# A change to a kernel

A Trainium2 kernel in raw Bass. Each change is traced through the code before it is run; then its result is given, and at the end why.

## The inputs

From the reference program:

~~~python
kernel_name = 'mk_flamingo_gated_d2_seqx_r2_3e72f8'
~~~

The reference program's inputs, by name, type and shape:

~~~text
x: float32 [2, 2048, 512]
ctx_1024: float32 [2, 154, 512]
mask_BxSxS2_ik0: int32 [2, 2048, 154]
g_xattn: float32 [2]
g_ffn: float32 [2]
L0_xattn_wq_w: float32 [512, 512]
L0_xattn_wk_w: float32 [512, 512]
L0_xattn_wv_w: float32 [512, 512]
L0_xattn_dense_w: float32 [512, 512]
L0_xattn_wq_b: float32 [512]
L0_xattn_wk_b: float32 [512]
L0_xattn_wv_b: float32 [512]
L0_xattn_dense_b: float32 [512]
L0_ffn_W1: float32 [512, 2048]
L0_ffn_b1: float32 [2048]
L0_ffn_W2: float32 [2048, 512]
L0_ffn_b2: float32 [512]
L1_xattn_Wq: float32 [512, 512]
L1_xattn_bq: float32 [512]
L1_xattn_Wk: float32 [512, 512]
L1_xattn_bk: float32 [512]
L1_xattn_Wv: float32 [512, 512]
L1_xattn_bv: float32 [512]
L1_xattn_qn_scale: float32 [512]
L1_xattn_qn_bias: float32 [512]
L1_xattn_kn_scale: float32 [512]
L1_xattn_kn_bias: float32 [512]
L1_xattn_vn_scale: float32 [512]
L1_xattn_vn_bias: float32 [512]
L1_xattn_Wo: float32 [512, 512]
L1_xattn_bo: float32 [512]
L1_ffn_w1: float32 [512, 2048]
L1_ffn_b1: float32 [2048]
L1_ffn_w2: float32 [2048, 512]
L1_ffn_b2: float32 [512]
~~~

## The kernel

This version passes the check below. Parts that the changes do not touch are left out, as marked.

~~~python
import concourse.bass as bass
from concourse import mybir
from concourse.alu_op_type import AluOpType as ALU
from contextlib import ExitStack
from dataclasses import dataclass
import math
import numpy as np
DT = mybir.dt
F32, F32R, BF16, F16, I32 = DT.float32, DT.float32r, DT.bfloat16, DT.float16, DT.int32
ACT = mybir.ActivationFunctionType
AX = mybir.AxisListType
B, S, D = 2, 2048, 512
KEYS, HEADS, DH = 154, 16, 32
INNER = 2048
P = 128
KT = D // P
MT = INNER // P
GH = P // DH
CHUNK = 512
QT = CHUNK // P
CPB = S // CHUNK
NCH = B * CPB
TAIL = KEYS - P
SLOT = 32
KPAD = P + SLOT
# ... lines 26 to 33 left out
T2, T8 = 2048, 8192
EARLY = 8 * T2
# ... lines 36 to 38 left out
KEYS_AT = 29 * T2
MIDDLE = 42 * T2
LATE = 67 * T2
LAST = 95 * T2
ODD = 103 * T2
def hi_lo_matmul(nc, out, lhs, rhs, first, last):
    passes = ((0, 0), (0, 1), (1, 0))
    for n, (a, b) in enumerate(passes):
        done = nc.tensor.matmul(out, lhs[a], rhs[b], start=first and n == 0,
                                stop=last and n == len(passes) - 1)
    return done
@dataclass
class Keys:
# ... lines 52 to 59 stand in the diff
    def __init__(self, nc, ctx, prefix):
        self.nc, self.ctx, self.prefix, self.sems = nc, ctx, prefix, []
# ... lines 62 to 75 left out
    def at(self, name, offset, shape, dt=F32):
        with ExitStack() as skip:
            if offset:
                skip.enter_context(self.nc.sbuf_tensor(f"{self.prefix}_{name}_skip", [P, offset // 4], F32))
            return skip.enter_context(self.nc.sbuf_tensor(f"{self.prefix}_{name}", shape, dt))
# ... lines 81 to 88 left out
def constants_phase(nc, ident, ident_bf, gates, ident_dram, gates_dram):
    with ExitStack() as ctx:
# ... lines 91 to 98 left out
        def _(act):
            act.wait_ge(loaded, 32)
            nc.scalar.activation(gates[:, :], gates[:, :], ACT.Tanh).then_inc(cast, 1)
            nc.scalar.activation(ident_bf[:, :], ident[:, :], ACT.Copy).then_inc(cast, 1)
class Front:
# ... lines 104 to 108 left out
        self.hi, self.lo, self.raw = ({x: place.at(f"{x}_{y}", o + T8 * i, [P, KT * D], dt)
                                       for x, o in base.items()}
                                      for i, y, dt in ((0, "hi", F32R), (1, "lo", F32R), (1, "raw", F32)))
# ... lines 112 to 121 left out
    def after(self, name, half=-1):
# ... lines 123 to 128 left out
    def round_hi(self, act, name):
        x = name.rstrip("01")
        act.wait_ge(self.loaded[name], 16)
        for a, b in self.parts[name]:
            self.nc.scalar.activation(self.hi[x][:, a:b], self.raw[x][:, a:b], ACT.Copy).then_inc(self.s_hi, 1)
    def take_lo(self, dve, name):
        x = name.rstrip("01")
        for i, (a, b) in enumerate(self.parts[name]):
            dve.wait_ge(self.s_hi, self.after(name, i))
            self.nc.vector.tensor_tensor(self.lo[x][:, a:b], self.raw[x][:, a:b],
                                         self.hi[x][:, a:b].bitcast(F32), ALU.subtract).then_inc(self.s_lo, 1)
def layer_phase(nc, pre, w, ident, ident_bf, gate, gate_f, norm, place, x_in, front, ahead, src,
                mid, dst):
    with ExitStack() as ctx:
        n = Named(nc, ctx, pre + "lay")
        at = place.at
# ... lines 145 to 152 stand in the diff
        ctx_v = [x[:, :].rearrange("p (b k c) -> p b k c", b=B, k=KT) for x in ctx_v]
        k_nat = at("k_nat", MIDDLE + 21 * T2, [P, 2 * B, D])
        v_nat = at("v_nat", LATE + 6 * T8, [P, B, D])
        kv_rows = at("kv_rows", LATE + 6 * T8 + 2 * T2, [P, 2, D])
        v_rows = at("v_rows", LATE + 3 * T8, [P, 2, D])
        k_all = at("k_all", LATE + 4 * T8, [P, B, KT, KPAD])
        pick_raw = at("pick_raw", MIDDLE + T2, [P, 2 * KT, P])
        qT0 = None if norm else [at(f"qT0_{x}", EARLY + i * T8, [P, KT, CHUNK], F32R)
                                 for i, x in enumerate(("hi", "lo"))]
        if norm:
# ... lines 163 to 173 stand in the diff
        qT1 = [at(f"qT1_{x}", MIDDLE + 5 * T2 + i * T8, [P, KT, CHUNK], F32R)
               for i, x in enumerate(("hi", "lo"))]
        p_main = at("p_main", MIDDLE + 13 * T2, [P, 2, GH, CHUNK])
        p_tail = at("p_tail", MIDDLE + 21 * T2, [P, KT, CHUNK])
        xT = [at(f"xT_{x}", LATE + i * T8, [P, KT, CHUNK], F32R) for i, x in enumerate(("hi", "lo"))]
        cT = xT
        c_sb = at("c_sb", LATE + 2 * T8, [P, 2, KT, CHUNK])
        s_sb = at("s_sb", LATE + 4 * T8, [P, CHUNK])
# ... lines 182 to 210 left out
        hold, gather = small("hold", [P, 1]), small("gather", [P, HEADS])
        q_col = small("q_col", [P, 2, KT])
# ... lines 213 to 220 left out
        bank = [n.ps(f"bank{i}", [P, 512]) for i in range(2)]
        score = n.ps("score", [P, GH + 2, 512])
        values, sums = score[:, GH, :], score[:, GH + 1, :]
# ... lines 224 to 226 left out
        kv_zeroed, kv_ps, kv_bias = n.sem("kv_zeroed"), n.sem("kv_ps"), n.sem("kv_bias")
        kv_st, kv_agg, kv_eps, kv_rs = (n.sem(s) for s in ("kv_st", "kv_agg", "kv_eps", "kv_rs"))
        k_col_done, k_norm, kT_ps, k_out = (n.sem(s) for s in ("k_col_done", "k_norm", "kT_ps", "k_out"))
        k_hi, bd_done, k_lo = n.sem("k_hi"), n.sem("bd_done"), n.sem("k_lo")
        v_scaled, v_ready, v_placed = n.sem("v_scaled"), n.sem("v_ready"), n.sem("v_placed")
# ... lines 232 to 238 left out
        q_ps, q_hi, q_lo = n.sem("q_ps"), n.sem("q_hi"), n.sem("q_lo")
        q_row, q_st, q_agg, q_eps, q_rs, q_norm = (n.sem(s) for s in
                                                   ("q_row", "q_st", "q_agg", "q_eps", "q_rs", "q_norm"))
        qT_ps, q_filled = n.sem("qT_ps"), n.sem("q_filled")
# ... lines 243 to 248 left out
        score_ps, exp_done = n.sem("score_ps"), n.sem("exp_done")
# ... lines 250 to 270 left out
        qT_of = lambda it: qT1 if norm or it % 2 else qT0
# ... lines 272 to 276 left out
        SEED0 = 4
        N_SEED = NM - SEED0
# ... lines 279 to 284 stand in the diff
                           (keys.v_main if u % 2 == 0 else v_nat)[:, (u - 4) // 2, :])
        kT_bank = lambda b, t: score[:, 2 + t // 2, :] if b == 0 else (values if t < 2 else sums)[:, :]
        @block.sync
        def _(sp):
# ... lines 289 to 308 left out
                    sp.dma_start(maskT_in[:, i, :], w["maskT"][it, i]).then_inc(maskT_in_sem[i], 16)
            def load_residual(i):
# ... lines 311 to 317 stand in the diff
                sp.dma_start(x_in[:, :, :], src_v[last]).then_inc(last_loaded, 16)
            def store(i):
# ... lines 320 to 326 left out
            def weights(m):
                if m < 2:
                    sp.wait_ge(q_ps, KT * NCH)
# ... lines 330 to 353 left out
            sp.dma_start(pick_raw[:, :, :], w["pick"]).then_inc(consts_in, 16)
            sp.dma_start(e_main[:, :, :], w["e_main"]).then_inc(consts_in, 16)
            sp.dma_start(e_tail[:, :], w["e_tail"]).then_inc(consts_in, 16)
            sp.dma_start(gather[:, :], w["gather"]).then_inc(consts_in, 16)
            sp.dma_start(gate_bias[:, :], w["bd_rows"]).then_inc(consts_in, 16)
            sp.dma_start(q_col[:, :, :], w["q_col"]).then_inc(consts_in, 16)
# ... lines 360 to 367 left out
            sp.wait_ge(kv_ps, 8)
# ... lines 369 to 415 left out
        def _(pool):
# ... lines 417 to 419 left out
            nc.gpsimd.memset(keys.v_tail[:, :, :, :], 0.0).then_inc(kv_zeroed, 1)
            nc.gpsimd.memset(keys.bd[:, :, :, :, :].bitcast(F32), 0.0).then_inc(kv_zeroed, 1)
# ... lines 422 to 434 left out
            def rstd_of(it, mv_done, eps_done, done, m, r, e):
                pool.wait_ge(mv_done, QT * it + QT)
                nc.gpsimd.tensor_tensor(r[:, :], m[:, :, 1], e, ALU.add).then_inc(eps_done, 1)
# ... lines 438 to 444 left out
            def add_bias(i, rows):
# ... lines 446 to 449 left out
                to = x_in if i == last else xg
                nc.gpsimd.tensor_tensor(to[:, :, :], to[:, :, :],
                                        rows[:, :].unsqueeze(1).broadcast_to([P, QT, D]),
                                        ALU.add).then_inc(xg_done, 1)
            def widen(it, ts):
                pool.wait_ge(recip_done, it + 1)
                for t in ts:
                    if KT * it + t >= RB:
                        pool.wait_ge(rT_ps, KT * it + t - RB + 1)
                    nc.gpsimd.tensor_copy(
                        r_wide[:, t % RB, :, :].rearrange("p q (j d) -> p (q j) d", j=GH),
                        rs[:, t, :, :].rearrange("p q j -> p (q j)").unsqueeze(2)
                        .broadcast_to([P, QT * GH, DH])).then_inc(widened, 1)
# ... lines 463 to 468 left out
            def kv_rstd_of(u):
                pool.wait_ge(kv_agg, u + 1)
                nc.gpsimd.tensor_scalar(kv_rstd[:, u:u + 1], kv_mv[:, u, 1:2], HEAD_LN_EPS, None,
                                        ALU.add).then_inc(kv_eps, 1)
# ... lines 473 to 476 left out
                x_rstd_of(0)
# ... lines 478 to 486 stand in the diff
            x_rstd_of(1)
# ... lines 488 to 523 left out
        def _(act):
# ... lines 525 to 530 left out
            def k_out_of(b):
                if norm:
                    act.wait_ge(k_col_done, 1)
                for t in range(KT):
                    act.wait_ge(kT_ps, b * KT + t // 2 * 2 + 2)
                    src = kT_bank(b, t)[:, (t % 2) * 256:(t % 2) * 256 + KPAD]
                    if norm:
                        nc.scalar.activation(k_all[:, b, t, :], src, ACT.Identity,
                                             scale=k_col[:, 0, t:t + 1],
                                             bias=k_col[:, 1, t:t + 1]).then_inc(k_out, 1)
                    else:
                        nc.scalar.activation(k_all[:, b, t, :], src, ACT.Copy,
                                             scale=float(DH) ** -0.5).then_inc(k_out, 1)
            def k_hi_of(b):
# ... lines 545 to 566 stand in the diff
                for k in ks:
                    act.wait_ge(xT_ps, KT * i + k + 1)
# ... lines 569 to 591 stand in the diff
                    act.wait_ge(c_out, KT * it)
# ... lines 593 to 595 left out
                nc.scalar.activation(max_banks(it, m).rearrange("p a (h k) -> p a h k", h=2),
                                     mask_add[:, m % QT, :].unsqueeze(1).unsqueeze(1)
                                     .broadcast_to([P, 2, 2, KEYS]), ACT.Copy).then_inc(seeded, 1)
# ... lines 599 to 607 left out
            def exps_tail(it):
                for t in range(KT):
                    act.wait_ge(score_ps, NS * it + t + 1)
                    if it:
                        act.wait_ge(p_used, KT * (it - 1) + t + 1)
                    nc.scalar.activation(p_tail[:, t, :], score[:, t, :], ACT.Exp).then_inc(exp_done, 1)
            def exps_main(it, t):
                if KT * it + t >= 2:
                    act.wait_ge(p_used, KT * it + t - 1)
                for j in range(GH):
                    act.wait_ge(score_ps, NS * it + KT + GH * t + j + 1)
                    nc.scalar.activation(p_main[:, t % 2, j, :], score[:, j, :], ACT.Exp)\
                        .then_inc(exp_done, 1)
            def c_evict(it, t):
# ... lines 622 to 624 left out
                nc.scalar.activation(c_sb[:, it % 2, t, :], values[:, :], ACT.Copy).then_inc(c_out, 1)
            def s_evict(it):
                act.wait_ge(p_used, KT * it + KT)
# ... lines 628 to 634 stand in the diff
                    act.wait_ge(q_ps, KT * (it + 2) + KT)
                for t in ts:
                    act.wait_ge(c_normed, KT * it + t + 1)
                    nc.scalar.activation(cT[0][:, t, :], c_sb[:, it % 2, t, :], ACT.Copy)\
                        .then_inc(cT_hi, 1)
            def weights_hi(m):
                for i, ready in enumerate((w1_in, w2_in)):
# ... lines 642 to 644 left out
            def relu_hi(u):
# ... lines 646 to 648 left out
                nc.scalar.activation(full[u % 2][:, :], hid[u % 2][:, :], ACT.Relu,
                                     bias=b1[:, u % MT:u % MT + 1]).then_inc(h_full, 1)
# ... lines 651 to 655 left out
            def gelu_ends(u):
# ... lines 657 to 659 left out
                nc.scalar.activation(grid[u % 2][:, :], full[u % 2][:, :], ACT.Identity,
                                     bias=grid_bias[:, 2:3]).then_inc(gridded, 1)
# ... lines 662 to 666 left out
                nc.scalar.activation(at_grid[u % AB][:, :], grid[u % 2][:, :], ACT.Gelu,
                                     bias=grid_bias[:, 0:1]).then_inc(ends, 1)
                nc.scalar.activation(at_next[u % 2][:, :], grid[u % 2][:, :], ACT.Gelu,
                                     bias=grid_bias[:, 1:2]).then_inc(ends, 1)
            def rounded_hi(u):
                act.wait_ge(added, u + 1)
                nc.scalar.activation(at_grid[u % AB][:, :], at_grid[u % AB][:, :], ACT.Identity,
                                     bias=grid_bias[:, 3:4]).then_inc(rounded, 1)
# ... lines 675 to 677 left out
                nc.scalar.activation(h[0][u % HB][:, :], at_grid[u % AB][:, :], ACT.Identity,
                                     bias=grid_bias[:, 4:5]).then_inc(h_hi, 1)
# ... lines 680 to 691 left out
            if not norm:
                q_front(0, (2,))
            k_bd_of(0, (2, 3))
            if not norm:
                q_front(0, (3,))
# ... lines 697 to 703 stand in the diff
            for it in range(NCH):
# ... lines 705 to 741 left out
                elif not it:
# ... lines 743 to 763 stand in the diff
            if norm:
# ... lines 765 to 803 left out
            if norm:
                rounded_hi(MT * NCH - 1)
                for q in range(QT):
                    act.wait_ge(y_bias, QT * last + q + 1)
                    nc.scalar.activation(y_at[:, q, :], y_at[:, q, :], ACT.Identity,
                                         bias=grid_bias[:, 3:4]).then_inc(y_up, 1)
                    act.wait_ge(y_up, q + 1)
                    nc.scalar.activation(y_at[:, q, :], y_at[:, q, :], ACT.Identity,
                                         bias=grid_bias[:, 4:5]).then_inc(y_round, 1)
        @block.vector
        def _(dve):
# ... lines 815 to 834 left out
            def maskT_front(it):
                for i, to in enumerate((mask_tail[:, :], mask_main[:, it % 2, :])):
                    dve.wait_ge(maskT_in_sem[i], 16 * it + 16)
                    if it and not i:
                        dve.wait_ge(score_ps, NS * (it - 1) + KT)
# ... lines 840 to 844 left out
            def seed_main(it, t):
                dve.wait_ge(maskT_done, 2 * it + 2)
                for j in range(GH - 1):
                    dve.wait_ge(exp_done, NS * it + GH * t + j + 1)
                    nc.vector.tensor_copy(score[:, j, :], mask_main[:, it % 2, :]).then_inc(dve_seeded, 1)
            def xT_front(i, ks=range(KT)):
                to, ps = (xT if i < NCH else xTf), (bank if i <= NCH else tr)
                for k in ks:
                    dve.wait_ge(xT_hi, KT * i + k + 1)
# ... lines 854 to 867 stand in the diff
                    nc.vector.tensor_tensor(qn[:, q, :], bank[q % 2][:, :], q_rows[:, :], ALU.add)\
                        .then_inc(q_row, 1)
                    dve.wait_ge(q_row, QT * it + q + 1)
# ... lines 871 to 876 left out
            def q_norm_apply(it):
                dve.wait_ge(q_rs, it + 1)
                for q in range(QT):
# ... lines 880 to 891 stand in the diff
                heads = max_banks(it if norm else 0, m).rearrange("p a (h k) -> p a h k", h=2)
                to = maxes[:, q, :].rearrange("p (j c) -> p j c", c=DH)[:, :, t]
                nc.vector.tensor_reduce(to, heads, AX.X, ALU.max).then_inc(max_done, 1)
            def c_back(it, ts):
                for t in ts:
# ... lines 897 to 899 left out
                    nc.vector.tensor_tensor(c, c, bank[t % 2][:, :], ALU.mult).then_inc(c_normed, 1)
# ... lines 901 to 903 left out
            def c_mult(it, ts):
                for t in ts:
                    c = c_sb[:, it % 2, t, :]
                    dve.wait_ge(rT_ps, KT * it + t + 1)
                    nc.vector.tensor_tensor(c, c, bank[t % 2][:, :], ALU.mult).then_inc(c_normed, 1)
# ... lines 909 to 911 left out
            def lo_of(it, t):
                dve.wait_ge(cT_hi, KT * it + t + 1)
                nc.vector.tensor_tensor(cT[1][:, t, :], c_sb[:, it % 2, t, :],
                                        cT[0][:, t, :].bitcast(F32), ALU.subtract).then_inc(cT_lo, 1)
# ... lines 916 to 920 left out
            def y_back(it, q):
# ... lines 922 to 924 left out
                to = (x_in if it == last else xg)[:, q, :]
                nc.vector.scalar_tensor_tensor(to, bank[q % 2][:, :], gate, to, ALU.mult, ALU.add).then_inc(y_done, 1)
# ... lines 927 to 944 left out
            def gelu_parts(u):
# ... lines 946 to 951 left out
                nc.vector.tensor_tensor(at_next[s][:, :], at_next[s][:, :], at_grid[u % AB][:, :],
                                        ALU.subtract).then_inc(slope, 1)
# ... lines 954 to 967 left out
            def rounded_lo(u):
                dve.wait_ge(h_hi, u + 1)
                nc.vector.scalar_tensor_tensor(h[1][u % HB][:, :], at_grid[u % AB][:, :], -ROUND_256,
                                               h[0][u % HB][:, :].bitcast(F32), ALU.add,
                                               ALU.subtract).then_inc(h_lo, 1)
            def y_plain(f):
# ... lines 974 to 976 left out
                for q in range(QT):
                    if f == last:
                        dve.wait_ge(h_row, q + 1)
                    nc.vector.scalar_tensor_tensor(xg[:, q, :], score[:, q, :], gate_f, xg[:, q, :],
                                                   ALU.mult, ALU.add).then_inc(yf_done, 1)
# ... lines 982 to 989 left out
            def y_rounded(f, q):
                dve.wait_ge(y_bias, QT * f + q + 1)
                nc.vector.tensor_scalar(y_at[:, q, :], y_at[:, q, :], ROUND_256, ROUND_256, ALU.add,
                                        ALU.subtract).then_inc(y_round, 1)
# ... lines 994 to 996 left out
                nc.vector.scalar_tensor_tensor(xg[:, q, :], y_at[:, q, :], gate_f, xg[:, q, :],
                                               ALU.mult, ALU.add).then_inc(yf_done, 1)
            def kv_evict(u):
# ... lines 1000 to 1003 left out
                dve.wait_ge(kv_ps, u + 1)
# ... lines 1005 to 1011 left out
            def k_normalise(u):
                dve.wait_ge(kv_rs, u + 1)
                nc.vector.tensor_scalar(k_nat[:, u, :], k_nat[:, u, :], kv_mv[:, u, 0:1],
                                        kv_rstd[:, u:u + 1], ALU.subtract, ALU.mult).then_inc(k_norm, 1)
            def v_normalise(i):
# ... lines 1017 to 1019 left out
                nc.vector.scalar_tensor_tensor(kv_to(u), kv_to(u), kv_mv[:, u, 0:1], v_rows[:, 0, :],
                                               ALU.subtract, ALU.mult).then_inc(v_scaled, 1)
                dve.wait_ge(v_scaled, i + 1)
# ... lines 1023 to 1034 stand in the diff
            if given:
                xT_front(0)
# ... lines 1037 to 1054 left out
            if norm:
# ... lines 1056 to 1062 left out
                q_norm_stats(0)
                norm_apply(1)
# ... lines 1065 to 1078 stand in the diff
                if not norm:
                    if m in (4, 8, 12, 15):
# ... lines 1081 to 1090 left out
            for it in range(last):
# ... lines 1092 to 1098 left out
                if norm:
# ... lines 1100 to 1108 left out
                    q_rows_front(it + 1, (2, 3))
                    q_norm_stats(it + 1)
# ... lines 1111 to 1119 stand in the diff
                    c_low(it - 1, (0, 1))
                elif it:
# ... lines 1122 to 1124 left out
                if it and norm:
                    c_low(it - 1, (2, 3))
# ... lines 1127 to 1137 stand in the diff
                    y_back(it - 1, 3)
                else:
# ... lines 1140 to 1220 left out
            if norm:
# ... lines 1222 to 1226 left out
                for q in range(QT + 1):
                    if q < QT:
                        dve.wait_ge(h_row, q + 1)
                        nc.vector.tensor_tensor(y_at[:, q, :], score[:, q, :], out_bias[:, :], ALU.add)\
                            .then_inc(y_bias, 1)
                    if q:
                        dve.wait_ge(y_round, QT * last + q)
                        nc.vector.scalar_tensor_tensor(xg[:, q - 1, :], y_at[:, q - 1, :], gate_f,
                                                       xg[:, q - 1, :], ALU.mult, ALU.add)\
                            .then_inc(yf_done, 1)
            else:
# ... lines 1238 to 1244 stand in the diff
                to = bank if i <= NCH else tr
                for k in ks:
# ... lines 1247 to 1257 left out
                    elif i:
                        pe.wait_ge(q_free, KT * (i - 1) + 3 + k)
# ... lines 1260 to 1265 left out
            def kv_part(u, k):
# ... lines 1267 to 1273 left out
                elif u > 5 and k == 0:
                    pe.wait_ge(q_free, u - 3)
# ... lines 1276 to 1278 left out
                if k == KT - 1:
                    done.then_inc(kv_ps, 1)
            def kT_front(b):
# ... lines 1282 to 1284 left out
                for t in range(KT):
                    to, at = kT_bank(b, t), (t % 2) * 256
                    nc.tensor.transpose(to[:, at:at + P], k_nat[:, 2 * b, t * P:(t + 1) * P], ident[:, :])
                    nc.tensor.transpose(to[:, at + P:at + KPAD],
                                        k_nat[0:SLOT, 2 * b + 1, t * P:(t + 1) * P],
                                        ident[0:SLOT, 0:SLOT]).then_inc(kT_ps, 1)
            def q_front(it, ts):
                if it == 0:
                    pe.wait_ge(s_lo, front.after("wq"))
# ... lines 1294 to 1300 stand in the diff
                        if norm:
                            lhs = [x[:, k, t * P:(t + 1) * P] for x in xT]
                            rhs = [x[:, k * D:(k + 1) * D] for x in wq]
                        else:
                            lhs = [x[:, k * D + t * P:k * D + (t + 1) * P] for x in wq]
                            rhs = [x[:, k, :] for x in xT]
                        done = hi_lo_matmul(nc, bank[t % 2][:, :], lhs, rhs, k == 0, k == KT - 1)
                    done.then_inc(q_ps, 1)
            def qT_front(it, ts):
                pe.wait_ge(q_norm, QT * it + QT)
                for t in ts:
                    if t >= 2:
                        pe.wait_ge(q_filled, KT * it + t - 1)
                    elif it >= 2:
                        pe.wait_ge(c_normed, KT * (it - 2) + t + 3)
                    for q in range(QT):
                        done = nc.tensor.transpose(bank[t % 2][:, q * P:(q + 1) * P],
                                                   qn[:, q, t * P:(t + 1) * P], ident[:, :])
                    done.then_inc(qT_ps, 1)
            def max_of(it, m):
# ... lines 1321 to 1324 left out
                if q == 0:
                    pe.wait_ge(q_hi, KT * it + t + 1)
                if seed:
                    pe.wait_ge(seeded, N_SEED * (it - 1) + m - SEED0 + 1)
                elif m >= 2:
                    pe.wait_ge(max_done, NM * it + m - 1)
                elif it:
                    pe.wait_ge(exp_done, NS * it)
# ... lines 1333 to 1339 stand in the diff
                        nc.tensor.matmul(to, ident_bf[:, :], mask_add[:, q, :].unsqueeze(1)
                                         .broadcast_to([P, 2, KEYS]), start=True, stop=False)
                    done = nc.tensor.matmul(to, qT_of(it)[0][:, t, q * P:(q + 1) * P],
                                            keys.bd[:, b, t, 2 * a:2 * a + 2, :],
                                            start=not norm, stop=True, skip_group_check=seed)
                done.then_inc(max_ps, 1)
            def neg_front(it):
# ... lines 1347 to 1351 left out
                for q in range(QT):
                    done = nc.tensor.transpose(sums[:, q * P:(q + 1) * P], maxes[:, q, :], ident[:, :])
# ... lines 1354 to 1384 stand in the diff
                        if i == 0:
                            if not norm:
# ... lines 1387 to 1391 left out
                        nc.tensor.matmul(score[:, j, :], k2[a][rows[j], b, t, 0:P], q2[c][rows[j], t, :],
                                         start=i == 0 and not norm, stop=False, skip_group_check=norm)
                for j in range(GH):
                    nc.tensor.matmul(score[:, j, :], pick[rows[j], t, :], negT[rows[j], :],
                                     start=False, stop=True, skip_group_check=norm).then_inc(score_ps, 1)
            def values_of(it, t):
                b = it // CPB
                pe.wait_ge(exp_done, NS * it + KT + GH * (t + 1))
                if KT * it + t:
                    pe.wait_ge(c_out, KT * it + t)
# ... lines 1402 to 1408 stand in the diff
                                     start=True, stop=False, skip_group_check=True)
                for j in range(GH):
                    head = GH * t + j
                    done = nc.tensor.matmul(values[DH * j:DH * (j + 1), :],
                                            keys.v_main[:, b, DH * head:DH * (head + 1)],
                                            p_main[:, t % 2, j, :], start=False, stop=True,
                                            skip_group_check=True)
# ... lines 1416 to 1422 left out
                if t == 0:
                    for g in range(KT):
                        done = nc.tensor.matmul(sums[DH * g:DH * (g + 1), :], e_tail[:, :],
                                                p_tail[:, g, :], start=False, stop=False,
                                                skip_group_check=True)
                done.then_inc(p_used, 1)
            def sums_front(it):
# ... lines 1430 to 1432 left out
                for q in range(QT):
                    done = nc.tensor.matmul(sums[:, q * HEADS:(q + 1) * HEADS],
                                            s_sb[:, q * P:(q + 1) * P], gather[:, :],
                                            start=True, stop=True)
                done.then_inc(sT_ps, 1)
            def recips(it, ts):
                for t in ts:
                    pe.wait_ge(widened, KT * it + t + 1)
                    if t < 2 and it == last - 1:
                        pe.wait_ge(h_full, t + 1)
# ... lines 1443 to 1449 stand in the diff
                        pe.wait_ge(c_normed, KT * it + t - 1)
                    for q in range(QT):
                        done = nc.tensor.transpose(bank[t % 2][:, q * P:(q + 1) * P],
# ... lines 1453 to 1455 left out
            def y_back(it, i):
# ... lines 1457 to 1463 left out
                elif k == 0 and norm and it + 2 < NCH:
                    pe.wait_ge(q_filled, KT * (it + 2) + q + 3)
# ... lines 1466 to 1605 left out
def flamingo_kernel(nc, d, out):
    with ExitStack() as ctx:
        sb = lambda name, shape, dt=F32: ctx.enter_context(nc.sbuf_tensor(name, shape, dt))
        ident, ident_bf = sb("ident", [P, P]), sb("ident_bf", [P, P], BF16)
        gates = sb("gates", [P, 4])
        streams = [nc.dram_tensor(f"stream{i}", [B * S, D], F32).ap() for i in range(3)]
# ... lines 1612 to 1620 left out
        for layer in range(2):
            pre = f"l{layer}_"
            to = streams[2] if layer == 0 else out
# ... lines 1624 to 1627 left out
def kernel(**inputs):
# ... lines 1629 to 1647 left out
    for j in range(GH):
        maskT[:, 0, SLOT * j:SLOT * j + TAIL] = mt[:, P:]
    d["maskT"] = maskT
    pick = np.zeros((P, 2 * KT, P), f32)
    e_main = np.zeros((P, KT, DH), f32)
    e_tail = np.zeros((P, DH), f32)
    gather = np.zeros((P, HEADS), f32)
# ... lines 1655 to 1666 stand in the diff
    for layer, names in enumerate((("wq_w", "wk_w", "wv_w", "dense_w", "wq_b", "wk_b", "wv_b", "dense_b"),
# ... lines 1668 to 1693 left out
~~~

## The check

Each version is built for the chip and then run in the instruction-level simulator with its race detector on. The run must end, and the outputs must be finite and agree with the reference within bounds. A version can fail by a data race, a semaphore race, a deadlock, NaN or inf, wrong values, a read of memory that it has not written, or a refusal by the build. The simulator fills memory that was never written with NaN and refuses most reads of bytes that still belong to an earlier tile.

## Change 1, to the kernel above

~~~diff
--- before.py
+++ after.py
@@ -52,8 +52,7 @@
     hi: object
     lo: object
     bd: object
-    tail_hi: object
-    tail_lo: object
+    tail: object
     v_main: object
     v_tail: object
 class Named:
@@ -145,8 +144,7 @@
         keys = Keys(at("k_hi", KEYS_AT, [P, B, KT, KPAD], F32R),
                     at("k_lo", KEYS_AT + 5120, [P, B, KT, KPAD], F32R),
                     at("k_bd", BD_AT, [P, B, KT, GH, KEYS], F32R),
-                    at("k_tail_hi", KEYS_AT + 10240, [P, B, KT, GH, SLOT], F32R),
-                    at("k_tail_lo", KEYS_AT + 14336, [P, B, KT, GH, SLOT], F32R),
+                    at("k_tail", KEYS_AT + 10240, [P, B, KT, SLOT]),
                     at("v_main", KEYS_AT + 18432, [P, B, D]),
                     at("v_tail", KEYS_AT + 22528, [P, B, KT, P]))
         ctx_v, wk_s, wv_s, wq, wd = (front.pair(x) for x in ("ctx", "wk", "wv", "wq", "wd"))
@@ -163,11 +161,12 @@
             qn = at("qn", EARLY, [P, QT, D])
             mask_main = at("mask_main", EARLY + 4 * T2, [P, 2, CHUNK], BF16)
             mask_tail = at("mask_tail", MIDDLE + 4 * T2, [P, CHUNK], BF16)
-            q_raw = at("q_raw", MIDDLE + 5 * T2 + T8, [P, KT, CHUNK])
             q_rows = at("q_rows", EARLY + 6 * T2, [P, D])
             maskT_in = at("maskT_in", EARLY + 7 * T2, [P, 2, CHUNK], I32)
             mask_in = at("mask_in", MASKS, [P, QT, KEYS], I32)
             mask_add = at("mask_add", MASKS + 2464, [P, QT, KEYS], BF16)
+        q_at = [KEYS_AT + 11264 + T2 * t for t in range(3)] + [EARLY + (5 if norm else 8) * T2]
+        q32 = [at(f"q32_{t}", o, [P, CHUNK]) for t, o in enumerate(q_at)]
         maxes = at("maxes", MIDDLE, [P, QT, P])
         pick = at("pick", MIDDLE + T2, [P, 2 * KT, P], F32R)
         negT = at("negT", MIDDLE + 3 * T2, [P, CHUNK], F32R)
@@ -279,6 +278,11 @@
         pair_of = lambda it, m: m % 2 if it == 0 or m < SEED0 else (m - 2) % 3
         pair_before = lambda m: m - 3 if m > SEED0 else None
         max_banks = lambda it, m: score[:, 2 * pair_of(it, m):2 * pair_of(it, m) + 2, 0:2 * KEYS]
+        group_of = lambda t, j: (t + j) % GH
+        V_RUNS = [(c, a, n) for c, runs in enumerate((((0, 1), (224, 3)), ((32, 2), (352, 1), (448, 1)),
+                                                      ((64, 3), (480, 1)), ((96, 4),))) for a, n in runs]
+        V_COPIES = len(V_RUNS)
+        v_tail_flat = keys.v_tail[:, :, :, :].rearrange("p b t c -> p b (t c)")
         own_rows = [slice(DH * j, DH * (j + 1)) for j in range(GH)]
         kv_bank = lambda u: score[:, u, :] if u < 4 else (values, sums, bank[0], bank[1])[u - 4][:, :]
         kv_to = lambda u: (k_nat[:, u, :] if u < 4 else
@@ -311,7 +315,7 @@
                 if i:
                     sp.wait_ge(stored, 16 * (i if i != NCH else last))
                 else:
-                    sp.wait_ge(v_placed, GH * B)
+                    sp.wait_ge(v_placed, V_COPIES * B)
                 sp.dma_start(xg[:, :, :], src_v[i] if i < NCH else mid_v[i - NCH]).then_inc(xg_loaded, 16)
             def load_last_residual():
                 sp.wait_ge(xT_ps, KT * (NCH + 1))
@@ -478,9 +482,6 @@
             if norm:
                 for u in range(4):
                     kv_rstd_of(u)
-            pool.wait_ge(kv_ps, 4)
-            nc.gpsimd.memset(keys.tail_hi[:, :, :, :, :].bitcast(F32), 0.0).then_inc(kv_zeroed, 1)
-            nc.gpsimd.memset(keys.tail_lo[:, :, :, :, :].bitcast(F32), 0.0).then_inc(kv_zeroed, 1)
             pool.wait_ge(consts_in, n_consts)
             nc.gpsimd.tensor_scalar(gate_bias[:, :], gate_bias[:, :], gate, None, ALU.mult)\
                 .then_inc(gate_bias_done, 1)
@@ -545,22 +546,28 @@
                 act.wait_ge(k_out, KT * b + KT)
                 nc.scalar.activation(keys.hi[:, b, :, :], k_all[:, b, :, :], ACT.Copy).then_inc(k_hi, 1)
             def k_bd_of(b, js):
-                act.wait_ge(kv_zeroed, 4)
+                act.wait_ge(kv_zeroed, 2)
                 act.wait_ge(k_out, KT * b + KT)
+                if js[0] == 0:
+                    nc.scalar.activation(keys.tail[:, b, :, :], k_all[:, b, :, P:KPAD], ACT.Copy)\
+                        .then_inc(bd_done, 1)
                 for j in js:
                     nc.scalar.activation(keys.bd[own_rows[j], b, :, j, :], k_all[own_rows[j], b, :, 0:KEYS],
                                          ACT.Copy).then_inc(bd_done, 1)
-                    nc.scalar.activation(keys.tail_hi[own_rows[j], b, :, j, :],
-                                         k_all[own_rows[j], b, :, P:KPAD], ACT.Copy).then_inc(bd_done, 1)
             def v_tail_of(b):
                 if norm:
                     act.wait_ge(v_ready, 2 * b + 2)
                 else:
                     act.wait_ge(kv_bias, 4 + 2 * b + 2)
-                for j in range(GH):
-                    v = v_nat[own_rows[j], b, :].rearrange("p (t g d) -> p t g d", t=KT, g=GH)
-                    nc.scalar.activation(keys.v_tail[own_rows[j], b, :, DH * j:DH * (j + 1)], v[:, :, j, :],
-                                         ACT.Copy).then_inc(v_placed, 1)
+                for c, at_col, runs in V_RUNS:
+                    if runs == 1:
+                        to, v = (x[own_rows[c], at_col:at_col + DH] for x in
+                                 (v_tail_flat[:, b, :], v_nat[:, b, :]))
+                    else:
+                        to, v = (x[own_rows[c], at_col:at_col + 96 * runs]
+                                 .rearrange("p (n s) -> p n s", s=96)[:, :, 0:DH]
+                                 for x in (v_tail_flat[:, b, :], v_nat[:, b, :]))
+                    nc.scalar.activation(to, v, ACT.Copy).then_inc(v_placed, 1)
             def xT_front(i, ks):
                 if i > NCH:
                     act.wait_ge(h_ps, MT * (i - NCH))
@@ -569,23 +576,18 @@
                     nc.scalar.activation((xT if i < NCH else xTf)[0][:, k, :],
                                          (bank if i <= NCH else tr)[k % 2][:, :], ACT.Copy)\
                         .then_inc(xT_hi, 1)
+            def q_fill(it, t):
+                act.wait_ge(qT_ps if norm else q_ps, KT * it + t + 1)
+                nc.scalar.activation(q32[t][:, :], bank[t % 2][:, :], ACT.Identity,
+                                     scale=q_col[:, 0, t:t + 1], bias=q_col[:, 1, t:t + 1])\
+                    .then_inc(q_filled, 1)
+            def q_hi_of(it, t):
+                act.wait_ge(q_filled, KT * it + t + 1)
+                nc.scalar.activation(qT_of(it)[0][:, t, :], q32[t][:, :], ACT.Copy).then_inc(q_hi, 1)
             def q_front(it, ts):
                 for t in ts:
-                    act.wait_ge(q_ps, KT * it + t + 1)
-                    nc.scalar.activation(qT_of(it)[0][:, t, :], bank[t % 2][:, :], ACT.Identity,
-                                         bias=q_col[:, 1, t:t + 1]).then_inc(q_hi, 1)
-            def q_raw_norm(it, t):
-                act.wait_ge(qT_ps, KT * it + t + 1)
-                nc.scalar.activation(q_raw[:, t, :], bank[t % 2][:, :], ACT.Identity,
-                                     scale=q_col[:, 0, t:t + 1], bias=q_col[:, 1, t:t + 1])\
-                    .then_inc(q_filled, 1)
-            def q_hi_norm(it, t):
-                act.wait_ge(q_filled, KT * it + t + 1)
-                nc.scalar.activation(qT1[0][:, t, :], q_raw[:, t, :], ACT.Copy).then_inc(q_hi, 1)
-            def q_front_norm(it, ts):
-                for t in ts:
-                    q_raw_norm(it, t)
-                    q_hi_norm(it, t)
+                    q_fill(it, t)
+                    q_hi_of(it, t)
             def seed_max(it, m):
                 if m == SEED0:
                     act.wait_ge(mask_done, it + 1)
@@ -628,7 +630,7 @@
                 if it:
                     act.wait_ge(sT_ps, it)
                 else:
-                    act.wait_ge(k_lo, (GH + 1) * B)
+                    act.wait_ge(k_lo, B)
                 nc.scalar.activation(s_sb[:, :], sums[:, :], ACT.Copy).then_inc(s_out, 1)
             def cT_back(it, ts):
                 if norm and it + 2 < NCH:
@@ -697,7 +699,7 @@
             k_hi_of(0)
             if norm:
                 act.wait_ge(zeroed, n_zero)
-                q_front_norm(0, range(KT))
+                q_front(0, range(KT))
             k_hi_of(1)
             k_bd_of(1, range(GH))
             act.wait_ge(pick_done, 2)
@@ -743,21 +745,21 @@
                     front.round_hi(act, "wd")
                 c_evict(it, 2)
                 if more and norm:
-                    q_front_norm(it + 1, (0,))
+                    q_front(it + 1, (0,))
                 if it:
                     cT_back(it - 1, (2, 3))
                 if more and norm:
-                    q_front_norm(it + 1, (1,))
+                    q_front(it + 1, (1,))
                 c_evict(it, 3)
                 if more and norm:
-                    q_raw_norm(it + 1, 2)
-                    q_raw_norm(it + 1, 3)
+                    q_fill(it + 1, 2)
+                    q_fill(it + 1, 3)
                 s_evict(it)
                 if more and norm:
                     for m in range(SEED0, NM):
                         seed_max(it + 1, m)
                         if m in (SEED0 + 1, SEED0 + 2):
-                            q_hi_norm(it + 1, m - SEED0 + 1)
+                            q_hi_of(it + 1, m - SEED0 + 1)
                 if it == last - 1:
                     weights_hi(0)
                     weights_hi(1)
@@ -854,14 +856,12 @@
                     nc.vector.tensor_tensor(to[1][:, k, :], ps[k % 2][:, :],
                                             to[0][:, k, :].bitcast(F32), ALU.subtract)\
                         .then_inc(xT_lo, 1)
-            def q_front(it, ts):
+            def q_low(it, ts):
                 for t in ts:
                     hi, lo = qT_of(it)
                     dve.wait_ge(q_hi, KT * it + t + 1)
-                    nc.vector.scalar_tensor_tensor(lo[:, t, :], bank[t % 2][:, :],
-                                                   q_col[:, 1, t:t + 1],
-                                                   hi[:, t, :].bitcast(F32), ALU.add,
-                                                   ALU.subtract).then_inc(q_lo, 1)
+                    nc.vector.tensor_tensor(lo[:, t, :], q32[t][:, :], hi[:, t, :].bitcast(F32),
+                                            ALU.subtract).then_inc(q_lo, 1)
             def q_rows_front(it, qs):
                 for q in qs:
                     dve.wait_ge(q_ps, QT * it + q + 1)
@@ -880,12 +880,6 @@
                     nc.vector.tensor_scalar(qn[:, q, :], qn[:, q, :], q_mv[:, q, 0:1],
                                             q_rstd[:, q:q + 1], ALU.subtract, ALU.mult)\
                         .then_inc(q_norm, 1)
-            def qT_front(it, ts):
-                for t in ts:
-                    dve.wait_ge(q_hi, KT * it + t + 1)
-                    nc.vector.tensor_tensor(qT1[1][:, t, :], q_raw[:, t, :],
-                                            qT1[0][:, t, :].bitcast(F32), ALU.subtract)\
-                        .then_inc(q_lo, 1)
             def max_of(it, m):
                 t, q = m // QT, m % QT
                 dve.wait_ge(max_ps, NM * it + m + 1)
@@ -1023,12 +1017,6 @@
                 nc.vector.scalar_tensor_tensor(kv_to(u), kv_to(u), kv_rstd[:, u:u + 1], v_rows[:, 1, :],
                                                ALU.mult, ALU.add).then_inc(v_ready, 1)
             def k_lo_of(b):
-                for j in range(GH):
-                    dve.wait_ge(bd_done, 2 * GH * b + 2 * j + 2)
-                    nc.vector.tensor_tensor(keys.tail_lo[own_rows[j], b, :, j, :],
-                                            k_all[own_rows[j], b, :, P:KPAD],
-                                            keys.tail_hi[own_rows[j], b, :, j, :].bitcast(F32),
-                                            ALU.subtract).then_inc(k_lo, 1)
                 dve.wait_ge(k_hi, b + 1)
                 nc.vector.tensor_tensor(keys.lo[:, b, :, :], k_all[:, b, :, :],
                                         keys.hi[:, b, :, :].bitcast(F32), ALU.subtract).then_inc(k_lo, 1)
@@ -1065,14 +1053,14 @@
                 q_norm_apply(0)
                 kv_evict(4)
                 kv_evict(5)
-                qT_front(0, range(KT))
+                q_low(0, range(KT))
             else:
-                q_front(0, (0, 1))
+                q_low(0, (0, 1))
                 norm_stats(1)
-                q_front(0, (2,))
+                q_low(0, (2,))
                 norm_apply(1)
-                q_front(0, (3,))
-            dve.wait_ge(kv_zeroed, 4)
+                q_low(0, (3,))
+            dve.wait_ge(kv_zeroed, 2)
             dve.wait_ge(ones_set, 1)
             for m in range(NM):
                 max_of(0, m)
@@ -1111,9 +1099,9 @@
                     seed_main(it, 3)
                     q_norm_apply(it + 1)
                 else:
-                    q_front(it + 1, (0, 1))
+                    q_low(it + 1, (0, 1))
                     norm_stats(it + 2)
-                    q_front(it + 1, (2, 3))
+                    q_low(it + 1, (2, 3))
                     norm_apply(it + 2)
                 if it and norm:
                     c_mult(it - 1, (2, 3))
@@ -1127,11 +1115,11 @@
                 elif it:
                     c_back(it - 1, (2, 3))
                 if norm:
-                    qT_front(it + 1, (0, 1))
+                    q_low(it + 1, (0, 1))
                 for m in range(NM):
                     max_of(it + 1, m)
                     if m in (6, 9) and norm:
-                        qT_front(it + 1, (m // 3,))
+                        q_low(it + 1, (m // 3,))
                     if it and m in (7, 11, 14):
                         y_back(it - 1, (m - 6) // 4)
                 if it:
@@ -1238,7 +1226,7 @@
                 y_plain(last)
         @block.tensor
         def _(pe):
-            q_free = q_filled if norm else q_lo
+            q_free = q_filled
             def xT_front(i, ks):
                 if i >= made:
                     pe.wait_ge(x_norm, QT * (i - made) + QT)
@@ -1294,7 +1282,7 @@
                 pe.wait_ge(xT_lo, KT * it + KT)
                 for t in ts:
                     if t >= 2:
-                        pe.wait_ge(q_row if norm else q_lo, KT * it + t - 1)
+                        pe.wait_ge(q_row if norm else q_filled, KT * it + t - 1)
                         if norm and it >= 2:
                             pe.wait_ge(c_normed, KT * (it - 2) + t - 1)
                     for k in range(KT):
@@ -1333,7 +1321,7 @@
                 elif m:
                     pe.wait_ge(k_out, KT)
                 if m == 0 and it % CPB == 0:
-                    pe.wait_ge(bd_done, 2 * GH * (b + 1))
+                    pe.wait_ge(bd_done, (GH + 1) * (b + 1))
                 for a in range(2):
                     to = max_banks(it if norm else 0, m)[:, a, :].rearrange("p (h k) -> p h k", h=2)
                     if norm and not seed:
@@ -1354,31 +1342,33 @@
                 done.then_inc(neg_ps, 1)
             def scores_tail(it):
                 b = it // CPB
-                hi, lo = qT_of(it)
-                pe.wait_ge(q_lo, KT * it + KT)
-                if it % CPB == 0:
-                    pe.wait_ge(k_lo, (GH + 1) * (b + 1))
-                for t in range(KT):
-                    kt = [x[:, b, t].rearrange("p j k -> p (j k)") for x in (keys.tail_hi, keys.tail_lo)]
-                    hi_lo_matmul(nc, score[:, t, :], kt, [hi[:, t, :], lo[:, t, :]], True, False)
+                pe.wait_ge(q_filled, KT * it + KT)
                 if norm:
                     pe.wait_ge(maskT_done, 2 * it + 1)
                     for t in range(KT):
-                        for c in range(GH):
-                            nc.tensor.matmul(score[own_rows[c], t, :], ident_bf[own_rows[t], own_rows[t]],
-                                             mask_tail[own_rows[t], :], start=False, stop=False,
-                                             skip_group_check=True)
+                        for j in range(GH):
+                            nc.tensor.matmul(score[own_rows[group_of(t, j)], t, :],
+                                             ident_bf[own_rows[j], own_rows[j]], mask_tail[own_rows[j], :],
+                                             start=True, stop=False, skip_group_check=True)
+                for t in range(KT):
+                    for j in range(GH):
+                        nc.tensor.matmul(score[own_rows[group_of(t, j)], t, :],
+                                         keys.tail[own_rows[j], b, t, :], q32[t][own_rows[j], :],
+                                         start=not norm, stop=False, skip_group_check=True)
             def scores_tail_max(it):
                 pe.wait_ge(neg_done, it + 1)
                 if it == 0:
                     pe.wait_ge(pick_done, 2)
                 for t in range(KT):
                     nc.tensor.matmul(score[:, t, :], pick[:, KT + t, :], negT[:, :], start=False,
-                                     stop=True).then_inc(score_ps, 1)
+                                     stop=True, skip_group_check=True).then_inc(score_ps, 1)
             def scores_main(it, t):
                 b = it // CPB
                 rows = [slice(DH * j, DH * (j + 1)) for j in range(GH)]
                 q2 = qT_of(it)
+                pe.wait_ge(q_lo, KT * it + t + 1)
+                if t == 0 and it % CPB == 0:
+                    pe.wait_ge(k_lo, b + 1)
                 k2 = (keys.hi, keys.lo)
                 for i, (a, c) in enumerate(((0, 0), (0, 1), (1, 0))):
                     for j in range(GH):
@@ -1402,7 +1392,7 @@
                 else:
                     pe.wait_ge(kv_bias, 8)
                 if t == 0 and it % CPB == 0:
-                    pe.wait_ge(v_placed, GH * (b + 1))
+                    pe.wait_ge(v_placed, V_COPIES * (b + 1))
                 for j in range(GH):
                     own = slice(DH * j, DH * (j + 1))
                     nc.tensor.matmul(values[own, :], keys.v_tail[:, b, t, own], p_tail[:, t, :],
@@ -1443,7 +1433,7 @@
                     elif norm and it + 2 < NCH:
                         pe.wait_ge(q_row, KT * (it + 2) + t + 1)
                     elif t < 2 and it + 2 < NCH:
-                        pe.wait_ge(q_lo, KT * (it + 2) + t + 3)
+                        pe.wait_ge(q_filled, KT * (it + 2) + t + 3)
                     elif t < 2:
                         pe.wait_ge(y_done, QT * (it - 1) + 3 + t)
                     else:
@@ -1655,12 +1645,12 @@
     for t in range(KT):
         e_main[:, t, t] = 1.0
         for j in range(GH):
-            own = slice(DH * j, DH * (j + 1))
+            c = (t + j) % GH
             pick[DH * j + t, t, :] = 1.0
-            pick[DH * j + t, KT + t, own] = 1.0
+            pick[DH * j + t, KT + t, DH * c:DH * (c + 1)] = 1.0
             pick[ONES_COL, KT + t, DH * j + TAIL:DH * (j + 1)] = -BIG
             gather[DH * j + t, GH * t + j] = 1.0
-            gather[DH * t + KT + j, GH * t + j] = 1.0
+            gather[DH * t + KT + c, GH * t + j] = 1.0
     for j in range(GH):
         e_tail[DH * j:DH * (j + 1), KT + j] = 1.0
     d |= {"pick": pick, "e_main": e_main, "e_tail": e_tail, "gather": gather}
~~~

### Trace

1. Hunks in order.
- `Keys`: `tail_hi`, `tail_lo` become one `tail`.
- Layout: `k_tail` is F32 at KEYS_AT+10240. `q_raw` goes. `q32[0..2]` sit at KEYS_AT+11264 onward and `q32[3]` at EARLY+5·T2 (norm) or EARLY+8·T2 (plain).
- Helpers: `group_of`, `V_RUNS`, `V_COPIES`, `v_tail_flat`.
- Sync: residual load waits `v_placed` at `V_COPIES * B`.
- Pool: two tail memsets and `wait_ge(kv_ps, 4)` go; `kv_zeroed` tops at 2.
- ACT: `k_bd_of`, `v_tail_of`, `q_fill`, `q_hi_of`, one `q_front`; `s_evict` waits `k_lo` at B; renamed calls.
- DVE: `q_low` replaces two functions; `k_lo_of` loses four subtracts; calls renamed.
- PE: `q_free = q_filled`, new `bd_done` count, rewritten `scores_tail`, `q_lo`/`k_lo` waits moved to `scores_main`, `v_placed` count, `recips` wait.
- Host: `pick` and `gather` rotated by (t+j)%4.

2. Bytes in the keys region. `k_tail` is 2·4·32·4 = 1024, so 10240..11264. `q32[0..2]` end at 11264+6144 = 17408, below `v_main` at 18432. Norm `q32[3]` takes 13·T2..14·T2; `mask_main` ends at 13·T2 and `q_rows` starts at 14·T2. Plain `q32[3]` takes 16·T2..17·T2, right after `qT0_lo` ends at 16·T2. No overlap among the printed tensors. BD_AT, MASKS, the front bases and the feed-forward buffers are left out, so their clearance cannot be confirmed.

3. Is the removed Pool wait on `kv_ps` 4 needed for the new users? `keys.tail` is written after `k_out`, which follows the transposes of the K rows, hence K projections. `q32` is written after `q_ps` or `qT_ps`. Whether PE issues K projections before `q_front(0)` is in left-out lines. `kv_part` for u of 6 and 7 waits for `q_free` 3 and 4, so only those two are visibly after q.

4. V placement by hand. Group c needs flat columns 128t+32j with (t+j)%4 = c.
- c=0: 0, 224, 320, 416; runs (0,1), (224,3) step 96 match, end 512.
- c=1: 32, 128, 352, 448; runs (32,2), (352,1), (448,1) match.
- c=2: 64, 160, 256, 480; runs (64,3), (480,1) match.
- c=3: 96, 192, 288, 384; run (96,4) matches, end 480.
Eight copies, so `V_COPIES` = 8 per batch. Sync waits 16; PE waits 8 then 16. Slices divide by 96 and stay within 512. The untouched blocks remain zero from the Pool memset, and `kv_zeroed` 2 covers both remaining memsets.

5. `bd_done`: one tail copy when `js[0] == 0` plus four block copies is 5 per batch. `range(GH)[0]` is 0. The (2,3) call adds no tail copy, so the first call for batch 0, left out, must start at 0. PE waits 5 at it=0 and 10 at it=4. `max_of` carries the wait and precedes `scores_tail` of that chunk.

6. `k_lo`: one increment per batch. `scores_main` waits 1, then 2; `s_evict(0)` waits 2 before `s_sb` overwrites `k_all`. The other readers of `k_all`, the tail, block and `k_hi_of` copies, are on ACT; `k_lo` 2 follows `k_hi` 2, which ACT raises after all of them for batch 0, the part that `s_sb` overwrites. Consistent.

7. Rotation in the mathematics. For (t,j), `keys.tail` rows j times `q32[t]` rows j lands in output group c. `pick[DH*j+t, KT+t, group c]` sends head (t,j)'s negative maximum there. The pad −BIG covers all four groups. `e_tail` sums group c of bank g into row DH·g+KT+c, and `gather[DH*t+KT+c, GH*t+j]` collects it. t=1, j=3: c=0, V column 224, sum row 36, output column 7. All agree. t=3, j=1 gives c=0, V column 416, sum row 100, column 13.

8. Accumulation. Each (bank t, quadrant c) gets exactly one j. Norm: mask matmul with `start=True` over 512 columns, then keys with `start=False`, then the full-height maximum matmul. Plain: the key matmul starts. The Trainium skill's PSUM page makes the clear bank × quadrant, so one group does not clear another's bits. Mask rows come from `mask_tail[own_rows[j]]`, a replicated host layout.

9. Row tiles in one bank? Within bank t, j=0..3 are four row tiles. The PSUM page quotes a vendor ban on different row tiles in one bank at once, while its measured collision is bank × quadrant. Here quadrants are distinct, and mask and key matmuls of one quadrant share row tile j. By the measured rule no collision occurs; the stricter reading leaves some risk. The later 128-row matmul meets the same quadrants, using every row group.

10. Operands: both inputs F32, K=32, M=32, N=512, partition starts multiples of 32, output one bank. `q_fill` reads PSUM on ACT and writes SBUF F32. `q_low` reads two SBUF operands starting at partition 0. Legal.

11. Bank release. Only ACT's `q_fill` now reads the q bank, since `q_low` reads `q32`. So `q_filled` is the right counter in `xT_front`, `q_front`, `kv_part` and `recips`: t=2 waits KT·it+1, releasing bank 0.

12. Overwrite of `q32` by `q_fill(it+1,t)`. Readers are PE `scores_tail(it)`, DVE `q_low(it,t)` and ACT `q_hi_of(it,t)`, whose `q_hi` `q_low` waits for. Norm: fills for t=0,1 come after `c_evict(it,2)`, hence after tail scores were waited on and after `scores_main(it,2)`, which waited `q_lo` KT·it+3. Fills 2 and 3 follow `c_evict(it,3)`, which covers `q_lo` KT·it+4. Plain: the calls within the loop are left out. The old plain `qT` was double-buffered over chunks; `q32` is single. The place of these calls cannot be settled.

13. Write before read: `scores_tail` waits `q_filled` KT·it+4; `scores_main(it,t)` waits `q_lo` KT·it+t+1. At it=0, t=0 that is 1, at it=7, t=3 it is 32. DVE emits q_low t=2,3 at m=6 and 9, before the last maxima, so no cycle forms.

14. Plain layer scale. The old q path used only `bias=q_col[:, 1]`; now `scale=q_col[:, 0]` applies too. The whole `q_col` is loaded, so it is written memory. Its plain-layer row 0 is built in left-out host lines; 1.0 is required. K carries the DH^-0.5 factor already.

15. Weighing. All counts, column runs and rotations that can be computed agree. Open points are the plain-layer `q_col` scale, unseen aliases of `q32[3]`, and the plain `q_front` position. The riskiest new access is `q_fill` rewriting `q32`, closed for norm by `exps_tail`'s `score_ps` wait plus `scores_main`'s `q_lo` wait. No printed line yields a failure, so a pass is the forecast; if it fails, a race on `q32` is the likeliest.

Verdict before the run: it passes the check (chance of passing: 73 in 100).

### Result

The version passed the check. It also gave the right result on a Trainium2 chip.

## Why change 1 passed

A near version failed with a data race:

~~~text
PsumBankConflict: PSUM bank conflict (core 0): PE WRITE(l1_lay_score) and the earlier PE WRITE(l1_lay_score) both use PSUM bank 2, partitions 32-63, and nothing orders them: the earlier instruction is PE instruction #6014 and engine PE is only synchronized with PE instructions through #6000. PSUM collision: two Tensor Engine matmuls from different row tiles (stationary operands at SBUF partitions 0 and 32, tiling mode 32x32) write the same PSUM bank quadrant (partitions 32-63 and 32-63) without ordering. The PE array runs different row tiles of one tiling mode concurrently; on trn2 this is NRT error 1004 (PSUM_COLLISION) at 4 or more fp32 columns per matmul and silently wrong sums at 1-2 col [cut]
~~~

From that version to this one:

~~~diff
--- before.py
+++ after.py
@@ -1347,8 +1347,8 @@
                     pe.wait_ge(maskT_done, 2 * it + 1)
                     for t in range(KT):
-                        for c in range(GH):
-                            nc.tensor.matmul(score[own_rows[c], t, :], ident_bf[own_rows[t], own_rows[t]],
-                                             mask_tail[own_rows[t], :], start=True, stop=False,
-                                             skip_group_check=True)
+                        for j in range(GH):
+                            nc.tensor.matmul(score[own_rows[group_of(t, j)], t, :],
+                                             ident_bf[own_rows[j], own_rows[j]], mask_tail[own_rows[j], :],
+                                             start=True, stop=False, skip_group_check=True)
                 for t in range(KT):
                     for j in range(GH):
~~~

The fragile place is the mask seeding in the norm branch of `scores_tail`. Each quadrant of `score[:, t, :]` takes a mask matmul and then a 32-row key matmul, both from PE, with no wait between them. This version uses `ident_bf[own_rows[j], own_rows[j]]` and `mask_tail[own_rows[j], :]` into `own_rows[group_of(t, j)]`. The key matmul reads `keys.tail[own_rows[j], b, t, :]` into the same group. Both writers of a quadrant therefore sit in row tile j.

The near version seeded all four quadrants of bank t from row tile t: `ident_bf[own_rows[t], own_rows[t]]` into `own_rows[c]`. Key matmul j still wrote group (t+j)%4 from row tile j, so the two agreed only where j = t. The message names row tiles 0 and 32 and partitions 32-63 of PSUM bank 2. Group 1 gets key row j=1 at t=0 and j=0 at t=1, so either bank gives that pair; `bank[0]` and `bank[1]` are allocated before `score`, so PSUM bank 2 is `score[:, 0, :]` and t is 0.

The deciding rule is in the message: different row tiles of one tiling mode run concurrently, so they may not write one bank quadrant unordered. The PSUM page measured the same collision. Different quadrants of one bank passed in both the simulator and the chip run.

The trace in hindsight. The forecast was right. Step 9 decided it: "mask and key matmuls of one quadrant share row tile j" is exactly what the near version lacked. One sentence of step 11 is too wide: "Only ACT's `q_fill` now reads the q bank" holds for the plain layer, but in the norm layer the Vector engine's `q_rows_front` reads `bank[q % 2]` for the projection, and `q_front` and `recips` wait there on `q_row`. The change leaves those norm waits alone, so the forecast does not suffer. The counts recheck: eight V copies per batch, five `bd_done` per batch, one `k_lo` per batch, 17408 as the end of `q32[2]`, column 224 for t=1, j=3.

Steps 2, 3, 5, 12 and 14 rested partly on left-out lines: other aliases, the K and q order, the first `k_bd_of` call for batch 0, the plain `q_front` position, and row 0 of the plain `q_col`. The passing run settles these for the tested inputs. It also settles the stricter reading left open in step 9 for this kernel's pattern, with disjoint quadrants of one bank written from four row tiles.

To carry over. When full-height matmuls are split into 32-row ones, check for each PSUM bank and quadrant that unsynchronised TensorE writers of one tiling mode, mask seeds included, take their operands from the same row tile.
